# A change to a kernel

A Trainium2 kernel in Tile for eight cores. Each change is traced through the code before it is run; then its result is given, and at the end why.

## The inputs

From the reference program:

~~~python
kernel_name = 'mk_xattn_ffn_d2_seqx_r4_84fd2f'
~~~

The reference program's inputs, by name, type and shape, before any split over the cores:

~~~text
x: bfloat16 [8, 256, 256]
ctx_1024: bfloat16 [8, 256, 256]
L0_xattn_ifgate_w: bfloat16 [16, 768]
L0_xattn_ifgate_b: bfloat16 [16]
L0_xattn_outnorm_w: bfloat16 [256]
L0_ffn_w1: bfloat16 [1024, 256]
L0_ffn_b1: bfloat16 [1024]
L0_ffn_w2: bfloat16 [256, 1024]
L0_ffn_b2: bfloat16 [256]
L1_ffn_Wg: bfloat16 [256, 8]
L1_ffn_bg: bfloat16 [8]
L1_ffn_W1: bfloat16 [8, 256, 1024]
L1_ffn_b1: bfloat16 [8, 1024]
L1_ffn_W2: bfloat16 [8, 1024, 256]
L1_ffn_b2: bfloat16 [8, 256]
~~~

## The kernel

This version passes the check below. Parts that the changes do not touch are left out, as marked.

~~~python
import numpy as np
from contextlib import ExitStack
from concourse import bass, mybir
from concourse.masks import make_identity
F32 = mybir.dt.float32
BF = mybir.dt.bfloat16
H16 = mybir.dt.float16
ACT = mybir.ActivationFunctionType
OP = mybir.AluOpType
AX = mybir.AxisListType
MESH = ("core_a", "core_b", "hbm")
NEG = -30000.0
MAGIC = 1536.0
LOGF = float(np.log(np.float32(1.0 - 10 * 1e-8)))
SC = float(1.0 / np.sqrt(32.0))
LNEXP = "natural_log_exp_and_others"
def input_shard_spec():
    return {"x": (MESH, None, None), "ctx_1024": (MESH, None, None)}
def kernel(tc, ins, outs):
    nc = tc.nc
    V, S, T, G, Y = nc.vector, nc.scalar, nc.tensor, nc.gpsimd, nc.sync
    out = outs[0]
    with ExitStack() as es:
        cst = es.enter_context(tc.tile_pool(name="cst", bufs=1))
        wrk = es.enter_context(tc.tile_pool(name="wrk", bufs=1))
        rot = es.enter_context(tc.tile_pool(name="rot", bufs=2))
        psm = es.enter_context(tc.tile_pool(name="psm", bufs=6, space=bass.MemoryType.PSUM))
        psp = es.enter_context(tc.tile_pool(name="psp", bufs=2, space=bass.MemoryType.PSUM))
        def bank(dt=F32, pool=None):
            n = 512 if dt == F32 else 1024
            return (pool or psm).tile([128, n], dt, tag="b", name="bk")
        def pbank(dt=F32):
            return bank(dt, psp)
        def after(inst):
            return tc.issue_after(getattr(inst, "ins", inst))
        acl = S.preload_act_table_set(LNEXP)
        x_in = cst.tile([128, 2, 256], BF, name="x_in")
        cx = cst.tile([128, 2, 258], BF, name="cx")
        ifw = cst.tile([128, 768], BF, name="ifw")
        V.memset(ifw[:].bitcast(F32), 0.0)
        ifb = cst.tile([1, 16], BF, name="ifb")
        w1n = cst.tile([128, 8, 256], BF, name="w1n")
        rows = cst.tile([1, 2, 256], BF, name="rows")
        w2n = cst.tile([128, 2, 1024], BF, name="w2n")
        b1r = cst.tile([128, 1024], BF, name="b1r")
        wg = cst.tile([128, 2, 8], BF, name="wg")
        bg = cst.tile([1, 8], BF, name="bg")
        mb1 = cst.tile([128, 8, 8], BF, name="mb1")
        mb2 = cst.tile([128, 256], BF, name="mb2")
        W1 = cst.tile([128, 8, 2, 1024], BF, name="W1")
        W2 = cst.tile([128, 8, 8, 256], BF, name="W2")
# ... lines 52 to 64 left out
        ms.enter_context(tc.manual_schedule(engines={mybir.EngineType.PE, mybir.EngineType.Activation, mybir.EngineType.DVE, mybir.EngineType.Pool}))
        onesf = cst.tile([128, 128], F32, name="onesf")
        V.memset(onesf[:], 1.0)
        onesb = cst.tile([1, 128], BF, name="onesb")
        V.memset(onesb[:], 1.0)
        idf = cst.tile([128, 128], F32, name="idf")
        G.affine_select(out=idf[:], in_=onesf[:], pattern=[[-1, 128]], base=0, channel_multiplier=1,
                        compare_op=OP.is_equal, fill=0.0)
        idb = cst.tile([128, 128], BF, name="idb")
        V.tensor_copy(idb[:], idf[:])
        utri = cst.tile([128, 128], H16, name="utri")
        G.affine_select(out=utri[:], in_=onesf[:], pattern=[[1, 128]], base=0, channel_multiplier=-1,
                        compare_op=OP.is_ge, fill=0.0)
        def cbias(v, name):
            t = cst.tile([128, 1], F32, name=name)
            V.memset(t[:], v)
            return t
        e5 = cbias(1e-5, "e5")
        e10 = cbias(1e-10, "e10")
        one1 = cbias(1.0, "one1")
        mg15 = cbias(-15.0, "mg15")
        KS = float(np.sqrt(32e-6))
        ebd = cbias(5e-5 / SC * KS, "ebd")
        ebm = cbias(float(-np.log(SC)), "ebm")
        idh = cst.tile([128, 128], H16, name="idh")
        V.tensor_copy(idh[:], idf[:])
        onesh = cst.tile([128, 128], H16, name="onesh")
        V.tensor_copy(onesh[:], onesf[:])
        onesB = cst.tile([128, 128], BF, name="onesB")
        V.tensor_copy(onesB[:], onesf[:])
        nid = cst.tile([128, 128], H16, name="nid")
        V.tensor_scalar(out=nid[:], in0=idf[:], scalar1=-1.0, scalar2=None, op0=OP.mult)
        sel = cst.tile([128, 8], H16, name="sel")
        V.tensor_tensor(out=sel[:], in0=idh[:, 0:8], in1=idh[:, 64:72], op=OP.add)
        gspT = wrk.tile([128, 256], H16, name="gspT")
        G.memset(gspT[:].bitcast(F32), 0.0)
        Gt = wrk.tile([128, 256], H16, name="Gt")
        G.memset(Gt[:].bitcast(F32), 0.0)
        kZ = cst.tile([128, 8, 256], BF, name="kZ")
        G.memset(kZ[:].rearrange("p a b -> p (a b)").bitcast(F32), 0.0)
        mk = cst.tile([128, 256], H16, name="mk")
        G.memset(mk[:].bitcast(F32), 0.0)
        G.affine_select(out=mk[:], in_=mk[:], pattern=[[1, 256]], base=0, channel_multiplier=-1,
                        compare_op=OP.is_ge, fill=NEG)
        nbig = cst.tile([8, 256], F32, name="nbig")
        G.memset(nbig[:], -3e38)
        va = cst.tile([128, 2, 8, 33], BF, name="va")
        G.memset(va[:, :, :, 32:33], 1.0)
        G.tensor_copy(va[:, :, :, 0:32], cx[:, :, 0:256].rearrange("p n (h d) -> p n h d", h=8))
        iar = wrk.tile([128, 256], BF, name="iar")
# ... lines 115 to 118 left out
        gwb = wrk.tile([128, 2, 128], BF, name="gwb")
        G.memset(gwb[:].rearrange("p a b -> p (a b)").bitcast(F32), 0.0)
        dti = cst.tile([128, 256], F32, name="dti")
# ... lines 122 to 131 left out
        def small(nm, n=1, dt=F32):
            return wrk.tile([128, n], dt, name=nm)
        fq = []
        def fill(n=1):
            for _ in range(n):
                if fq:
                    fq.pop(0)()
        class N:
            pass
        def ternary(wn, nm_, dstv):
            fl = wn[:].rearrange("p a b -> p (a b)")
            o = N()
            o.be = cst.tile([128, 1], F32, name=nm_ + "be")
            o.ib = cst.tile([128, 1], F32, name=nm_ + "ib")
            def p1():
                o.ter = rot.tile([128, 2, 2048], BF, tag="ter", name="ter", bufs=1)
                ab_ = o.ter[:, 0]
                U16 = mybir.dt.uint16
                V.tensor_scalar(out=ab_.bitcast(U16), in0=fl.bitcast(U16), scalar1=0x7FFF, scalar2=None, op0=OP.bitwise_and)
                pt = pbank()
                for q in range(4):
                    T.matmul(pt[:], lhsT=onesB[:], rhs=ab_[:, q * 512:(q + 1) * 512], start=(q == 0), stop=(q == 3))
                jk = rot.tile([128, 512], BF, tag="jk", name="jk", bufs=1)
                S.activation(out=jk[:], in_=pt[:], func=ACT.Copy, accum_out=o.be[:])
            def p2():
                V.tensor_scalar(out=o.be[:], in0=o.be[:], scalar1=1.0 / 262144.0, scalar2=1e-5, op0=OP.mult, op1=OP.max)
                V.reciprocal(o.ib[:], o.be[:])
            def p3():
                V.tensor_scalar(out=o.ter[:, 0], in0=fl, scalar1=o.ib[:], scalar2=192.0, op0=OP.mult, op1=OP.add)
            def p4():
                V.tensor_scalar(out=o.ter[:, 1], in0=o.ter[:, 0], scalar1=193.0, scalar2=191.0, op0=OP.min, op1=OP.max)
            fq.extend([p1, p2, p3, p4])
            for q in range(4):
                def p5(q=q):
                    pt = pbank(BF)
                    for j in range(4):
                        T.transpose(pt[:, j * 128:(j + 1) * 128], o.ter[:, 1, dstv[0](q, j)], idb[:])
                    d = dstv[1](q)
                    if q % 2:
                        S.activation(out=d, in_=pt[:, 0:512], func=ACT.Copy, bias=-192.0)
                    else:
                        V.tensor_scalar(out=d, in0=pt[:, 0:512], scalar1=-192.0, scalar2=None, op0=OP.add)
                fq.append(p5)
            return o
        w1T = cst.tile([128, 2, 1024], BF, name="w1T")
        w2T = cst.tile([128, 8, 256], BF, name="w2T")
        gain = cst.tile([128, 256], F32, name="gain")
        b2b = cst.tile([128, 256], F32, name="b2b")
        def frows():
            pb = pbank()
            T.matmul(pb[:, :], lhsT=onesb[:], rhs=rows[:].rearrange("o a b -> o (a b)"), start=True, stop=True)
            S.activation(out=gain[:], in_=pb[:, 0:256], func=ACT.Identity, bias=one1[:])
            S.copy(b2b[:], pb[:, 256:512])
        def i1(q, j):
            k, f = q // 2, (q % 2) * 4 + j
            return slice(f * 256 + k * 128, f * 256 + k * 128 + 128)
        def i2(q, j):
            ft, dh = q * 2 + j // 2, j % 2
            return slice(dh * 1024 + ft * 128, dh * 1024 + ft * 128 + 128)
        t1 = ternary(w1n, "w1", (i1, lambda q: w1T[:, q // 2, (q % 2) * 512:(q % 2) * 512 + 512]))
        fq.append(frows)
        kf = cst.tile([128, 2, 256], BF, name="kf")
        dec = cst.tile([128, 256], F32, name="dec")
        cT = cst.tile([128, 2, 256], BF, name="cT")
        cTf = cT[:].rearrange("p a b -> p (a b)")
        pk = cst.tile([128, 512], F32, name="pk")
        def k1():
            V.tensor_scalar(out=pk[:], in0=cTf, scalar1=0.0, scalar2=None, op0=OP.max)
            S.activation(out=dec[:], in_=dti[:], func=ACT.Exp, scale=LOGF)
            S.activation(out=pk[:], in_=pk[:], func=ACT.Ln, bias=one1[:], scale=1.0)
            G.affine_select(out=dec[:], in_=dec[:], pattern=[[1, 256]], base=0, channel_multiplier=-1,
                            compare_op=OP.is_ge, fill=0.0)
        def k2():
            V.scalar_tensor_tensor(out=pk[:], in0=cTf, scalar=0.0, in1=pk[:], op0=OP.min, op1=OP.add)
            S.activation(out=kf[:].rearrange("p a b -> p (a b)"), in_=pk[:], func=ACT.Exp, scale=5.0)
        fq.extend([k1, k2])
        t2 = ternary(w2n, "w2", (i2, lambda q: w2T[:, q * 2:(q + 1) * 2, :].rearrange("p a b -> p (a b)")))
        mvA = wrk.tile([128, 2, 2], F32, name="mvA")
        stA = wrk.tile([128, 2, 6], F32, name="stA")
        xn = wrk.tile([128, 2, 256], BF, name="xnA")
# ... lines 212 to 215 left out
        rsA = small("rsA", 2)
        S.activation(out=rsA[:], in_=mvA[:, :, 1], func=ACT.Ln, bias=e5[:], scale=1.0)
        S.activation(out=rsA[:], in_=rsA[:], func=ACT.Exp, scale=-0.5)
        pw = pbank(BF)
        for k in range(6):
            T.transpose(pw[:, k * 128:(k + 1) * 128], ifw[:, k * 128:(k + 1) * 128], idb[:])
        ifT = cst.tile([128, 6, 16], BF, name="ifT")
        S.copy(ifT[:], pw[:, 0:768].rearrange("p (k g) -> p k g", k=6)[:, :, 0:16])
# ... lines 224 to 227 left out
        for t in range(2):
            V.tensor_scalar(out=xn[:, t, :], in0=x_in[:, t, :], scalar1=mvA[:, t, 0:1], scalar2=rsA[:, t:t + 1], op0=OP.subtract, op1=OP.mult)
        S.copy(cTf, pc[:, 0:512])
        pq = bank(BF)
        for t in range(2):
            for c in range(2):
                T.transpose(pq[:, c * 256 + t * 128:c * 256 + t * 128 + 128], xn[:, t, c * 128:(c + 1) * 128], idb[:])
        qT = wrk.tile([128, 2, 256], BF, name="qT")
        V.tensor_copy(qT[:].rearrange("p a b -> p (a b)"), pq[:, 0:512])
        pg = pbank()
        for t in range(2):
            sl = slice(t * 128, (t + 1) * 128)
            o = pg[:, t * 16:t * 16 + 16]
            T.matmul(o, lhsT=onesb[:], rhs=ifb[:], start=True, stop=False)
# ... lines 242 to 245 left out
        r = wrk.tile([128, 2, 16], F32, name="r")
        S.activation(out=r[:].rearrange("p a b -> p (a b)"), in_=pg[:, 0:32], func=ACT.Exp, scale=2.0 / 15.0)
        V.tensor_scalar(out=r[:], in0=r[:], scalar1=1.0, scalar2=None, op0=OP.add)
        V.reciprocal(r[:], r[:])
        ef = wrk.tile([128, 2, 8], F32, name="ef")
        S.activation(out=ef[:], in_=r[:, :, 8:16], func=ACT.Exp, scale=30.0, bias=mg15[:])
        L = wrk.tile([128, 2, 8], F32, name="L")
        S.activation(out=L[:], in_=ef[:], func=ACT.Ln, bias=one1[:], scale=1.0)
        ig = wrk.tile([128, 2, 8], F32, name="ig")
        V.tensor_scalar(out=ig[:], in0=r[:, :, 0:8], scalar1=-30.0, scalar2=15.0, op0=OP.mult, op1=OP.add)
        def kz(p, eng):
            src = pc[p * 32:p * 32 + 32, 0:512].rearrange("q (c s) -> q c s", c=2)
            dst = kZ[p * 32:p * 32 + 32].rearrange("q (c h) s -> q c h s", c=2)[:, :, p, :]
            (S.copy if eng is S else V.tensor_copy)(dst, src)
        kz(0, V)
        kz(1, S)
        Lh = wrk.tile([128, 2, 2, 8], H16, name="Lh")
        V.tensor_copy(Lh[:, 0], L[:])
        V.tensor_tensor(out=Lh[:, 1], in0=L[:], in1=Lh[:, 0], op=OP.subtract)
        kz(2, V)
        kz(3, S)
        pcs = pbank()
        for i in range(2):
            T.matmul(pcs[:, 0:8], lhsT=utri[:], rhs=Lh[:, i, 0, :], start=(i == 0), stop=(i == 1))
        for i in range(2):
            T.matmul(pcs[:, 8:16], lhsT=onesh[:], rhs=Lh[:, i, 0, :], start=(i == 0), stop=False)
        for i in range(2):
            T.matmul(pcs[:, 8:16], lhsT=utri[:], rhs=Lh[:, i, 1, :], start=False, stop=(i == 1))
        gs = wrk.tile([128, 2, 8], F32, name="gs")
        V.tensor_tensor(out=gs[:].rearrange("p a b -> p (a b)"), in0=ig[:].rearrange("p a b -> p (a b)"), in1=pcs[:, 0:16], op=OP.add)
        pgt = pbank()
        for t in range(2):
            T.transpose(pgt[0:8, t * 128:(t + 1) * 128], gs[:, t, :], idf[:])
        V.tensor_tensor_scan(out=Gt[0:8, :], data0=pgt[0:8, 0:256], data1=nbig[:], initial=-3e38, op0=OP.max, op1=OP.max)
        S.copy(gspT[0:8, :], pgt[0:8, 0:256])
        V.tensor_tensor(out=gspT[64:72, :], in0=pgt[0:8, 0:256], in1=gspT[0:8, :], op=OP.subtract)
        csb = wrk.tile([128, 2, 8], F32, name="csb")
        S.copy(csb[:].rearrange("p a b -> p (a b)"), pcs[:, 0:16])
        groups = [([0, 1], 0), ([2, 3], 0), ([4, 5], 0), ([6, 7], 0), ([0, 1, 2, 3], 1), ([4, 5, 6, 7], 1)]
        scs = []
        for gi, (heads, s) in enumerate(groups):
# ... lines 287 to 291 left out
            sc = wrk.tile([128, 512], BF, name=f"sc{gi}")
            if gi % 2 == 0:
                S.copy(sc[:], psc[:])
            else:
                V.tensor_copy(sc[:], psc[:])
            scs.append(sc)
        args = []
        for gi, (heads, s) in enumerate(groups):
            pa = bank()
            w = 256 if s == 0 else 128
            nh = len(heads)
            av = pa[:].rearrange("p (h w) -> p h w", w=w)
            T.matmul(av, lhsT=idh[:], rhs=mk[:, 0:w].unsqueeze(1).to_broadcast([128, nh, w]), start=True, stop=False)
            T.matmul(av, lhsT=gspT[:, s * 128:(s + 1) * 128],
                     rhs=sel[:, heads[0]:heads[-1] + 1].unsqueeze(2).to_broadcast([128, nh, w]), start=False, stop=False)
            args.append(av)
        sTs = []
        for gi, (heads, s) in enumerate(groups):
            w = 256 if s == 0 else 128
            for i, h in enumerate(heads):
                T.matmul(args[gi][:, i, :], lhsT=nid[:, h:h + 1].to_broadcast([128, 128]), rhs=Gt[:, 256 - w:256], start=False, stop=(i == len(heads) - 1))
            D = rot.tile([128, 512], BF, tag="D", name="D", bufs=3)
            S.activation(out=D[:], in_=args[gi].rearrange("p h w -> p (h w)"), func=ACT.Exp)
            sT = wrk.tile([128, len(heads), w], BF, name=f"sT{gi}")
            V.tensor_tensor(out=sT[:].rearrange("p a b -> p (a b)"), in0=scs[gi][:], in1=D[:], op=OP.mult)
            sTs.append(sT)
        pgn = pbank(H16)
        for t in range(2):
            T.transpose(pgn[:, t * 128:(t + 1) * 128], Gt[:, t * 128:(t + 1) * 128], idh[:])
        nm = wrk.tile([128, 2, 8], F32, name="nm")
        V.tensor_tensor(out=nm[:], in0=csb[:], in1=pgn[:, 0:256].rearrange("p (a b) -> p a b", a=2)[:, :, 0:8], op=OP.subtract)
        em = wrk.tile([128, 2, 8], F32, name="em")
        S.activation(out=em[:], in_=nm[:], func=ACT.Exp, bias=ebm[:], scale=1.0)
        fill(9)
        x1 = wrk.tile([128, 2, 256], F32, name="x1")
# ... lines 327 to 335 left out
        sq = wrk.tile([128, 2, 8, 32], F32, name="sqA")
        og = wrk.tile([128, 2, 8, 32], F32, name="ogA")
        d = wrk.tile([128, 2, 8], F32, name="dA")
        ss = wrk.tile([128, 2, 8], F32, name="ssA")
        for t in range(2):
            pv = pvs[t]
            S.activation(out=sq[:, t], in_=pv[:, :, 0:32], func=ACT.Square)
            V.scalar_tensor_tensor(out=d[:, t], in0=pv[:, :, 32], scalar=-1.0, in1=em[:, t, :], op0=OP.mult, op1=OP.max)
            V.tensor_tensor(out=d[:, t], in0=d[:, t], in1=pv[:, :, 32], op=OP.max)
        S.activation(out=d[:], in_=d[:], func=ACT.Square, scale=KS, bias=ebd[:])
        for t in range(2):
            V.tensor_reduce(out=ss[:, t], in_=sq[:, t], axis=AX.X, op=OP.add)
        V.tensor_tensor(out=ss[:], in0=ss[:], in1=d[:], op=OP.add)
        S.activation(out=ss[:], in_=ss[:], func=ACT.Ln, scale=1.0 / 32.0)
        S.activation(out=ss[:], in_=ss[:], func=ACT.Exp, scale=-0.5)
        for t in range(2):
            V.tensor_tensor(out=og[:, t], in0=pvs[t][:, :, 0:32], in1=gain[:].rearrange("p (h d) -> p h d", d=32), op=OP.mult)
        for t in range(2):
            V.tensor_tensor(out=og[:, t], in0=og[:, t], in1=ss[:, t].unsqueeze(2).to_broadcast([128, 8, 32]), op=OP.mult)
            V.tensor_tensor(out=x1[:, t, :], in0=og[:, t].rearrange("p h d -> p (h d)"), in1=x_in[:, t, :], op=OP.add)
        def stats2(x, nm):
            st = wrk.tile([128, 2, 6], F32, name=nm + "st")
            mv = wrk.tile([128, 2, 2], F32, name=nm + "mv")
            for t in range(2):
                V.bn_stats(out=st[:, t, :], in_=x[:, t, :])
            for t in range(2):
                V.bn_aggr(out=mv[:, t, :], in_=st[:, t, :])
            return mv
        x1b = wrk.tile([128, 2, 256], F32, name="x1b")
        xc = wrk.tile([128, 2, 256], F32, name="xc")
        MB, cB, kB, ab, iab, icB, lnB = (wrk.tile([128, 2], F32, name=n) for n in ("MB", "cB", "kB", "abB", "iab", "icB", "lnB"))
        q1 = wrk.tile([128, 2, 256], H16, name="q1")
        q1T = wrk.tile([128, 2, 2, 128], BF, name="q1T")
# ... lines 369 to 371 left out
        S.activation(out=lnB[:], in_=mv[:, :, 1], func=ACT.Ln, scale=1.0 + 1e-5, bias=e10[:])
        S.activation(out=icB[:], in_=lnB[:], func=ACT.Exp, scale=0.5)
        S.activation(out=cB[:], in_=lnB[:], func=ACT.Exp, scale=-0.5)
        gpre = S.preload_act_table_set("gelu_and_others") if False else None
        for t in range(2):
            V.tensor_scalar(out=xc[:, t, :], in0=x1[:, t, :], scalar1=mv[:, t, 0:1], scalar2=None, op0=OP.subtract)
        for t in range(2):
            V.tensor_reduce(out=MB[:, t:t + 1], in_=xc[:, t, :], axis=AX.X, op=OP.max, apply_absolute_value=True)
        V.tensor_scalar(out=MB[:], in0=MB[:], scalar1=1e-10, scalar2=1.0 / 127.0, op0=OP.max, op1=OP.mult)
# ... lines 381 to 383 left out
        V.scalar_tensor_tensor(out=iab[:], in0=kB[:], scalar=t1.ib[:], in1=icB[:], op0=OP.mult, op1=OP.mult)
        V.scalar_tensor_tensor(out=ab[:], in0=MB[:], scalar=t1.be[:], in1=cB[:], op0=OP.mult, op1=OP.mult)
        p1 = bank(H16)
# ... lines 387 to 395 left out
        V.tensor_tensor(out=iar[64:65, :], in0=pr[0:1, 0:256], in1=iar[0:1, :], op=OP.subtract)
        hh = wrk.tile([128, 2, 1024], F32, name="hh")
        am = wrk.tile([128, 2, 2], F32, name="am")
        sqa = wrk.tile([128, 2, 2], F32, name="sqa")
        phs = []
        for t in range(2):
            for n in range(2):
                ph = bank()
                for k in range(2):
                    T.matmul(ph[:], lhsT=q1T[:, t, k, :], rhs=w1T[:, k, n * 512:(n + 1) * 512], start=(k == 0), stop=False)
                phs.append(ph)
        for t in range(2):
            for n in range(2):
                T.matmul(phs[t * 2 + n][:], lhsT=iar[:, t * 128:(t + 1) * 128], rhs=b1r[:, n * 512:(n + 1) * 512], start=False, stop=True)
        for t in range(2):
            for n in range(2):
                hv = hh[:, t, n * 512:(n + 1) * 512]
                S.activation(out=hv, in_=phs[t * 2 + n][:], func=ACT.Gelu, scale=ab[:, t:t + 1])
                V.tensor_reduce(out=am[:, t, n:n + 1], in_=hv, axis=AX.X, op=OP.max, apply_absolute_value=True)
        M2, s2, c2, k2_, ab2 = (wrk.tile([128, 2], F32, name=n) for n in ("M2", "s2", "c2", "k2", "ab2"))
        q2 = wrk.tile([128, 2, 1024], H16, name="q2")
        x2 = wrk.tile([128, 2, 256], F32, name="x2")
        q2T = wrk.tile([128, 2, 8, 128], BF, name="q2T")
        fill(100)
        jkb = wrk.tile([128, 1024], BF, name="jkb")
        for t in range(2):
            S.activation(out=jkb[:], in_=hh[:, t, :], func=ACT.Square, accum_out=s2[:, t:t + 1])
        S.preload_act_table_set(LNEXP)
        S.activation(out=c2[:], in_=s2[:], func=ACT.Ln, scale=1.0 / 1024.0, bias=e5[:])
        S.activation(out=c2[:], in_=c2[:], func=ACT.Exp, scale=-0.5)
        V.tensor_tensor(out=M2[:], in0=am[:, :, 0], in1=am[:, :, 1], op=OP.max)
        V.tensor_scalar(out=M2[:], in0=M2[:], scalar1=float(1e-5 * np.sqrt(1e-5)), scalar2=1.0 / 127.0, op0=OP.max, op1=OP.mult)
        V.reciprocal(k2_[:], M2[:])
        p2s = []
        for t in range(2):
            V.tensor_scalar(out=q2[:, t], in0=hh[:, t], scalar1=k2_[:, t:t + 1], scalar2=MAGIC, op0=OP.mult, op1=OP.add)
            p2 = bank(H16)
            for j in range(8):
                T.transpose(p2[:, j * 128:(j + 1) * 128], q2[:, t, j * 128:(j + 1) * 128], idh[:])
            p2s.append(p2)
        for t in range(2):
            S.activation(out=q2T[:, t, 4:8].rearrange("p a b -> p (a b)"), in_=p2s[t][:, 512:1024], func=ACT.Copy, bias=-MAGIC)
            V.tensor_scalar(out=q2T[:, t, 0:4].rearrange("p a b -> p (a b)"), in0=p2s[t][:, 0:512], scalar1=-MAGIC, scalar2=None, op0=OP.add)
        V.scalar_tensor_tensor(out=ab2[:], in0=M2[:], scalar=t2.be[:], in1=c2[:], op0=OP.mult, op1=OP.mult)
        pys = []
        for t in range(2):
# ... lines 442 to 445 left out
        for t in range(2):
            V.scalar_tensor_tensor(out=x2[:, t, :], in0=pys[t][:, 0:256], scalar=ab2[:, t:t + 1], in1=x1b[:, t, :],
                                   op0=OP.mult, op1=OP.add)
        qf = wrk.tile([128, 2, 2, 128], BF, name="qf")
        rs_ = small("rsC", 2)
        x3 = wrk.tile([128, 2, 256], F32, name="x3")
        mv = stats2(x2, "C")
        S.activation(out=rs_[:], in_=mv[:, :, 1], func=ACT.Ln, bias=e5[:], scale=1.0)
        S.activation(out=rs_[:], in_=rs_[:], func=ACT.Exp, scale=-0.5)
        pp = wrk.tile([128, 2, 256], F32, name="pp")
        mm = wrk.tile([128, 2, 256], F32, name="mm")
        qn = wrk.tile([128, 2, 256], BF, name="qn")
# ... lines 458 to 465 left out
        for t in range(2):
# ... lines 467 to 469 left out
            if t == 0:
                V.tensor_copy(qf[:, t].rearrange("p a b -> p (a b)"), pqc[:, 0:256])
            else:
                S.copy(qf[:, t].rearrange("p a b -> p (a b)"), pqc[:, 0:256])
        p0s, C0s, pos = [], [], []
        for t in range(2):
# ... lines 476 to 479 left out
            C0 = wrk.tile([128, 256], BF, name=f"C0{t}")
# ... lines 481 to 486 left out
        for t in range(2):
            po = bank()
            for s in range(t + 1):
                T.matmul(po[:, 0:257], lhsT=C0s[t][:, s * 128:(s + 1) * 128], rhs=cx[:, s, 0:257], start=(s == 0), stop=(s == t))
            pos.append(po)
        rc = small("rc", 2)
        for t in range(2):
# ... lines 494 to 497 left out
        xT = wrk.tile([128, 2, 256], BF, name="xT")
        xTl = wrk.tile([128, 2, 256], BF, name="xTl")
        rsD = small("rsD", 2)
        xh = wrk.tile([128, 2, 256], BF, name="xh")
        xl = wrk.tile([128, 2, 256], BF, name="xl")
        xf = wrk.tile([128, 2, 256], F32, name="xf")
        mv = stats2(x3, "D")
        S.activation(out=rsD[:], in_=mv[:, :, 1], func=ACT.Ln, bias=e5[:], scale=1.0)
        S.activation(out=rsD[:], in_=rsD[:], func=ACT.Exp, scale=-0.5)
        for t in range(2):
            V.tensor_scalar(out=xh[:, t, :], in0=x3[:, t, :], scalar1=mv[:, t, 0:1], scalar2=rsD[:, t:t + 1], op0=OP.subtract, op1=OP.mult)
        for t in range(2):
            pqd = bank(BF)
# ... lines 511 to 513 left out
        mb1f = cst.tile([128, 8, 8], F32, name="mb1f")
        V.tensor_copy(mb1f[:], mb1[:])
        ob = wrk.tile([128, 2, 256], BF, name="ob")
        acc = wrk.tile([128, 2, 256], F32, name="acc")
        gw = wrk.tile([128, 2, 8], F32, name="gw")
        lg = wrk.tile([128, 2, 8], F32, name="lg")
        m8 = wrk.tile([128, 2, 8], F32, name="m8")
        df, th, wl = small("df", 2), small("thg", 2), small("wl", 2)
        ga = wrk.tile([128, 2, 8], F32, name="ga")
        gwT = wrk.tile([128, 256], BF, name="gwT")
        def gate1():
            for t in range(2):
                V.tensor_scalar(out=xf[:, t], in0=x3[:, t, :], scalar1=mv[:, t, 0:1], scalar2=rsD[:, t:t + 1], op0=OP.subtract, op1=OP.mult)
                V.tensor_tensor(out=xl[:, t, :], in0=xf[:, t], in1=xh[:, t, :], op=OP.subtract)
            pql = pbank(BF)
            for t in range(2):
                for k in range(2):
                    T.transpose(pql[:, k * 256 + t * 128:k * 256 + t * 128 + 128], xl[:, t, k * 128:(k + 1) * 128], idb[:])
            V.tensor_copy(xTl[:].rearrange("p a b -> p (a b)"), pql[:, 0:512])
        def gate2():
            pl = pbank()
            for t in range(2):
# ... lines 536 to 544 left out
            V.tensor_tensor(out=df[:], in0=m8[:, :, 0], in1=m8[:, :, 1], op=OP.subtract)
        def gate3():
            S.activation(out=th[:], in_=df[:], func=ACT.Tanh, scale=0.5)
            V.tensor_scalar(out=wl[:], in0=th[:], scalar1=-0.5, scalar2=0.5, op0=OP.mult, op1=OP.add)
            for t in range(2):
                V.tensor_scalar(out=ga[:, t, :], in0=lg[:, t, :], scalar1=m8[:, t, 0:1], scalar2=th[:, t:t + 1], op0=OP.is_ge, op1=OP.mult)
                V.tensor_scalar(out=gw[:, t, :], in0=lg[:, t, :], scalar1=m8[:, t, 1:2], scalar2=wl[:, t:t + 1], op0=OP.is_ge, op1=OP.mult)
            V.tensor_tensor(out=gw[:], in0=gw[:], in1=ga[:], op=OP.add)
            V.tensor_copy(gwb[:, :, 0:8], gw[:])
            pgw = pbank(BF)
            for t in range(2):
                T.transpose(pgw[:, t * 128:(t + 1) * 128], gwb[:, t, :], idb[:])
            V.tensor_copy(gwT[:], pgw[:, 0:256])
        def gate4():
            pbb = pbank()
            for t in range(2):
                T.matmul(pbb[:, t * 256:(t + 1) * 256], lhsT=gwT[:, t * 128:(t + 1) * 128], rhs=mb2[:], start=True, stop=True)
            V.tensor_tensor(out=acc[:].rearrange("p a b -> p (a b)"), in0=pbb[:], in1=x3[:].rearrange("p a b -> p (a b)"), op=OP.add)
        hTs = {}
        def up(e):
            hT = rot.tile([128, 8, 256], BF, tag="hT", name="hT", bufs=2)
            hTs[e] = hT
            wv = W1[:, e].rearrange("p n (q j) -> p n j q", j=8)
            for j2 in range(4):
# ... lines 569 to 573 left out
                for jj in range(2):
                    j = j2 * 2 + jj
                    S.activation(out=hT[:, j, :], in_=ph[:, jj * 256:(jj + 1) * 256], func=ACT.Gelu, bias=mb1f[:, e, j:j + 1], scale=1.0)
        def down(e):
            hT = hTs[e]
            py = pbank()
            for t in range(2):
                for j in range(8):
                    T.matmul(py[:, t * 256:(t + 1) * 256], lhsT=hT[:, j, t * 128:(t + 1) * 128], rhs=W2[:, e, j, :], start=(j == 0), stop=(j == 7))
            for t in range(2):
                dst = ob if e == 7 else acc
                V.scalar_tensor_tensor(out=dst[:, t, :], in0=py[:, t * 256:(t + 1) * 256], scalar=gw[:, t, e:e + 1], in1=acc[:, t, :],
                                       op0=OP.mult, op1=OP.add)
# ... lines 587 to 598 left out
        every = rot.tile([128, 8, 512], BF, tag="ter", name="every", bufs=1)
        obf = ob[:].rearrange("p a b -> p (a b)")
        with tc.collective(replica_groups=[list(range(8))], shared_outs=[every[:]], sems=1) as cc:
            (recv,) = cc.sems
            cc.remote_dma_broadcast_einops(every[:], obf, remote_sem=recv, repeat="R p f -> S p R f")
            cc.wait_inc(recv, 16, acquire=[every[:]])
# ... lines 605 to 608 left out
~~~

## The check

Each version is built for the chip and then run in the instruction-level simulator with its race detector on. The run must end, and the outputs must be finite and agree with the reference within bounds. A version can fail by a data race, a semaphore race, a deadlock, NaN or inf, wrong values, a read of memory that it has not written, or a refusal by the build. The simulator fills memory that was never written with NaN and refuses most reads of bytes that still belong to an earlier tile. Tile gives a tile its slot at its first write; tiles of one tag take their slots in the order in which the code first writes them, while other ready work may be reordered; a deadlock over slots is found when the kernel is built.

## Change 1, to the kernel above

~~~diff
--- before.py
+++ after.py
@@ -24,8 +24,13 @@
         cst = es.enter_context(tc.tile_pool(name="cst", bufs=1))
         wrk = es.enter_context(tc.tile_pool(name="wrk", bufs=1))
         rot = es.enter_context(tc.tile_pool(name="rot", bufs=2))
-        psm = es.enter_context(tc.tile_pool(name="psm", bufs=6, space=bass.MemoryType.PSUM))
+        psm = es.enter_context(tc.tile_pool(name="psm", bufs=5, space=bass.MemoryType.PSUM))
         psp = es.enter_context(tc.tile_pool(name="psp", bufs=2, space=bass.MemoryType.PSUM))
+        psw = es.enter_context(tc.tile_pool(name="psw", bufs=1, space=bass.MemoryType.PSUM))
+        pwarm = psw.tile([128, 512], F32, name="pwarm")
+        def warm(n):
+            for _ in range(n):
+                T.matmul(pwarm[:], lhsT=onesB[:], rhs=onesB[:, 0:1].to_broadcast([128, 512]), start=True, stop=True)
         def bank(dt=F32, pool=None):
             n = 512 if dt == F32 else 1024
             return (pool or psm).tile([128, n], dt, tag="b", name="bk")
@@ -131,47 +136,44 @@
             Y.dma_start(out=W2[:, e], in_=ins["L1_ffn_W2"][e].rearrange("(p j) d -> p j d", j=8))
         def small(nm, n=1, dt=F32):
             return wrk.tile([128, n], dt, name=nm)
-        fq = []
-        def fill(n=1):
-            for _ in range(n):
-                if fq:
-                    fq.pop(0)()
         class N:
             pass
-        def ternary(wn, nm_, dstv):
+        def ternary(wn, nm_, idx, dsts):
             fl = wn[:].rearrange("p a b -> p (a b)")
             o = N()
             o.be = cst.tile([128, 1], F32, name=nm_ + "be")
             o.ib = cst.tile([128, 1], F32, name=nm_ + "ib")
-            def p1():
+            cs = cst.tile([128, 1], F32, name=nm_ + "cs")
+            def absv():
+                U16 = mybir.dt.uint16
                 o.ter = rot.tile([128, 2, 2048], BF, tag="ter", name="ter", bufs=1)
-                ab_ = o.ter[:, 0]
-                U16 = mybir.dt.uint16
-                V.tensor_scalar(out=ab_.bitcast(U16), in0=fl.bitcast(U16), scalar1=0x7FFF, scalar2=None, op0=OP.bitwise_and)
-                pt = pbank()
-                for q in range(4):
-                    T.matmul(pt[:], lhsT=onesB[:], rhs=ab_[:, q * 512:(q + 1) * 512], start=(q == 0), stop=(q == 3))
-                jk = rot.tile([128, 512], BF, tag="jk", name="jk", bufs=1)
-                S.activation(out=jk[:], in_=pt[:], func=ACT.Copy, accum_out=o.be[:])
-            def p2():
-                V.tensor_scalar(out=o.be[:], in0=o.be[:], scalar1=1.0 / 262144.0, scalar2=1e-5, op0=OP.mult, op1=OP.max)
+                V.tensor_scalar(out=o.ter[:, 0].bitcast(U16), in0=fl.bitcast(U16), scalar1=0x7FFF, scalar2=None, op0=OP.bitwise_and)
+            def colsum():
+                o.pt = pbank()
+                for q in range(16):
+                    T.matmul(o.pt[:, 0:1], lhsT=o.ter[:, 0, q * 128:(q + 1) * 128], rhs=onesB[:, 0:1], start=(q == 0), stop=(q == 15))
+            def total(eng):
+                (S.copy if eng is S else V.tensor_copy)(cs[:], o.pt[:, 0:1])
+                T.matmul(o.pt[:, 1:2], lhsT=onesf[:], rhs=cs[:], start=True, stop=True)
+            def beta():
+                V.tensor_scalar(out=o.be[:], in0=o.pt[:, 1:2], scalar1=1.0 / 262144.0, scalar2=1e-5, op0=OP.mult, op1=OP.max)
                 V.reciprocal(o.ib[:], o.be[:])
-            def p3():
+            def rnd():
                 V.tensor_scalar(out=o.ter[:, 0], in0=fl, scalar1=o.ib[:], scalar2=192.0, op0=OP.mult, op1=OP.add)
-            def p4():
-                V.tensor_scalar(out=o.ter[:, 1], in0=o.ter[:, 0], scalar1=193.0, scalar2=191.0, op0=OP.min, op1=OP.max)
-            fq.extend([p1, p2, p3, p4])
-            for q in range(4):
-                def p5(q=q):
-                    pt = pbank(BF)
-                    for j in range(4):
-                        T.transpose(pt[:, j * 128:(j + 1) * 128], o.ter[:, 1, dstv[0](q, j)], idb[:])
-                    d = dstv[1](q)
-                    if q % 2:
-                        S.activation(out=d, in_=pt[:, 0:512], func=ACT.Copy, bias=-192.0)
-                    else:
-                        V.tensor_scalar(out=d, in0=pt[:, 0:512], scalar1=-192.0, scalar2=None, op0=OP.add)
-                fq.append(p5)
+            def clip(eng):
+                eng.tensor_scalar(out=o.ter[:, 1], in0=o.ter[:, 0], scalar1=193.0, scalar2=191.0, op0=OP.min, op1=OP.max)
+            def tr(q):
+                pt = pbank(BF)
+                for j in range(8):
+                    T.transpose(pt[:, j * 128:(j + 1) * 128], o.ter[:, 1, idx(q, j)], idb[:])
+                return pt
+            def ev(q, h, pt, eng):
+                d, src = dsts(q * 2 + h), pt[:, h * 512:(h + 1) * 512]
+                if eng is S:
+                    S.activation(out=d, in_=src, func=ACT.Copy, bias=-192.0)
+                else:
+                    V.tensor_scalar(out=d, in0=src, scalar1=-192.0, scalar2=None, op0=OP.add)
+            o.absv, o.colsum, o.total, o.beta, o.rnd, o.clip, o.tr, o.ev = absv, colsum, total, beta, rnd, clip, tr, ev
             return o
         w1T = cst.tile([128, 2, 1024], BF, name="w1T")
         w2T = cst.tile([128, 8, 256], BF, name="w2T")
@@ -182,30 +184,18 @@
             T.matmul(pb[:, :], lhsT=onesb[:], rhs=rows[:].rearrange("o a b -> o (a b)"), start=True, stop=True)
             S.activation(out=gain[:], in_=pb[:, 0:256], func=ACT.Identity, bias=one1[:])
             S.copy(b2b[:], pb[:, 256:512])
-        def i1(q, j):
-            k, f = q // 2, (q % 2) * 4 + j
+        def i1(k, f):
             return slice(f * 256 + k * 128, f * 256 + k * 128 + 128)
         def i2(q, j):
-            ft, dh = q * 2 + j // 2, j % 2
+            ft, dh = q * 4 + j // 2, j % 2
             return slice(dh * 1024 + ft * 128, dh * 1024 + ft * 128 + 128)
-        t1 = ternary(w1n, "w1", (i1, lambda q: w1T[:, q // 2, (q % 2) * 512:(q % 2) * 512 + 512]))
-        fq.append(frows)
+        t1 = ternary(w1n, "w1", i1, lambda q: w1T[:, q // 2, (q % 2) * 512:(q % 2) * 512 + 512])
+        t2 = ternary(w2n, "w2", i2, lambda q: w2T[:, q * 2:(q + 1) * 2, :].rearrange("p a b -> p (a b)"))
         kf = cst.tile([128, 2, 256], BF, name="kf")
         dec = cst.tile([128, 256], F32, name="dec")
         cT = cst.tile([128, 2, 256], BF, name="cT")
         cTf = cT[:].rearrange("p a b -> p (a b)")
         pk = cst.tile([128, 512], F32, name="pk")
-        def k1():
-            V.tensor_scalar(out=pk[:], in0=cTf, scalar1=0.0, scalar2=None, op0=OP.max)
-            S.activation(out=dec[:], in_=dti[:], func=ACT.Exp, scale=LOGF)
-            S.activation(out=pk[:], in_=pk[:], func=ACT.Ln, bias=one1[:], scale=1.0)
-            G.affine_select(out=dec[:], in_=dec[:], pattern=[[1, 256]], base=0, channel_multiplier=-1,
-                            compare_op=OP.is_ge, fill=0.0)
-        def k2():
-            V.scalar_tensor_tensor(out=pk[:], in0=cTf, scalar=0.0, in1=pk[:], op0=OP.min, op1=OP.add)
-            S.activation(out=kf[:].rearrange("p a b -> p (a b)"), in_=pk[:], func=ACT.Exp, scale=5.0)
-        fq.extend([k1, k2])
-        t2 = ternary(w2n, "w2", (i2, lambda q: w2T[:, q * 2:(q + 1) * 2, :].rearrange("p a b -> p (a b)")))
         mvA = wrk.tile([128, 2, 2], F32, name="mvA")
         stA = wrk.tile([128, 2, 6], F32, name="stA")
         xn = wrk.tile([128, 2, 256], BF, name="xnA")
@@ -216,6 +206,7 @@
         rsA = small("rsA", 2)
         S.activation(out=rsA[:], in_=mvA[:, :, 1], func=ACT.Ln, bias=e5[:], scale=1.0)
         S.activation(out=rsA[:], in_=rsA[:], func=ACT.Exp, scale=-0.5)
+        warm(3)
         pw = pbank(BF)
         for k in range(6):
             T.transpose(pw[:, k * 128:(k + 1) * 128], ifw[:, k * 128:(k + 1) * 128], idb[:])
@@ -228,12 +219,18 @@
         for t in range(2):
             V.tensor_scalar(out=xn[:, t, :], in0=x_in[:, t, :], scalar1=mvA[:, t, 0:1], scalar2=rsA[:, t:t + 1], op0=OP.subtract, op1=OP.mult)
         S.copy(cTf, pc[:, 0:512])
+        S.activation(out=dec[:], in_=dti[:], func=ACT.Exp, scale=LOGF)
+        G.affine_select(out=dec[:], in_=dec[:], pattern=[[1, 256]], base=0, channel_multiplier=-1,
+                        compare_op=OP.is_ge, fill=0.0)
+        warm(1)
         pq = bank(BF)
         for t in range(2):
             for c in range(2):
                 T.transpose(pq[:, c * 256 + t * 128:c * 256 + t * 128 + 128], xn[:, t, c * 128:(c + 1) * 128], idb[:])
         qT = wrk.tile([128, 2, 256], BF, name="qT")
         V.tensor_copy(qT[:].rearrange("p a b -> p (a b)"), pq[:, 0:512])
+        V.tensor_scalar(out=pk[:], in0=cTf, scalar1=0.0, scalar2=None, op0=OP.max)
+        t1.absv()
         pg = pbank()
         for t in range(2):
             sl = slice(t * 128, (t + 1) * 128)
@@ -245,6 +242,9 @@
                 T.matmul(o, lhsT=qT[:, c, sl], rhs=ifT[:, c, :], start=False, stop=(c == 1))
         r = wrk.tile([128, 2, 16], F32, name="r")
         S.activation(out=r[:].rearrange("p a b -> p (a b)"), in_=pg[:, 0:32], func=ACT.Exp, scale=2.0 / 15.0)
+        t1.colsum()
+        warm(4)
+        S.activation(out=pk[:], in_=pk[:], func=ACT.Ln, bias=one1[:], scale=1.0)
         V.tensor_scalar(out=r[:], in0=r[:], scalar1=1.0, scalar2=None, op0=OP.add)
         V.reciprocal(r[:], r[:])
         ef = wrk.tile([128, 2, 8], F32, name="ef")
@@ -257,6 +257,7 @@
             src = pc[p * 32:p * 32 + 32, 0:512].rearrange("q (c s) -> q c s", c=2)
             dst = kZ[p * 32:p * 32 + 32].rearrange("q (c h) s -> q c h s", c=2)[:, :, p, :]
             (S.copy if eng is S else V.tensor_copy)(dst, src)
+        t1.total(S)
         kz(0, V)
         kz(1, S)
         Lh = wrk.tile([128, 2, 2, 8], H16, name="Lh")
@@ -276,9 +277,13 @@
         pgt = pbank()
         for t in range(2):
             T.transpose(pgt[0:8, t * 128:(t + 1) * 128], gs[:, t, :], idf[:])
+        V.scalar_tensor_tensor(out=pk[:], in0=cTf, scalar=0.0, in1=pk[:], op0=OP.min, op1=OP.add)
+        S.activation(out=kf[:].rearrange("p a b -> p (a b)"), in_=pk[:], func=ACT.Exp, scale=5.0)
+        warm(2)
         V.tensor_tensor_scan(out=Gt[0:8, :], data0=pgt[0:8, 0:256], data1=nbig[:], initial=-3e38, op0=OP.max, op1=OP.max)
         S.copy(gspT[0:8, :], pgt[0:8, 0:256])
         V.tensor_tensor(out=gspT[64:72, :], in0=pgt[0:8, 0:256], in1=gspT[0:8, :], op=OP.subtract)
+        t1.beta()
         csb = wrk.tile([128, 2, 8], F32, name="csb")
         S.copy(csb[:].rearrange("p a b -> p (a b)"), pcs[:, 0:16])
         groups = [([0, 1], 0), ([2, 3], 0), ([4, 5], 0), ([6, 7], 0), ([0, 1, 2, 3], 1), ([4, 5, 6, 7], 1)]
@@ -295,7 +300,11 @@
             else:
                 V.tensor_copy(sc[:], psc[:])
             scs.append(sc)
-        args = []
+        t1.rnd()
+        t1.clip(V)
+        t2.absv()
+        frows()
+        sTs = []
         for gi, (heads, s) in enumerate(groups):
             pa = bank()
             w = 256 if s == 0 else 128
@@ -304,17 +313,16 @@
             T.matmul(av, lhsT=idh[:], rhs=mk[:, 0:w].unsqueeze(1).to_broadcast([128, nh, w]), start=True, stop=False)
             T.matmul(av, lhsT=gspT[:, s * 128:(s + 1) * 128],
                      rhs=sel[:, heads[0]:heads[-1] + 1].unsqueeze(2).to_broadcast([128, nh, w]), start=False, stop=False)
-            args.append(av)
-        sTs = []
-        for gi, (heads, s) in enumerate(groups):
-            w = 256 if s == 0 else 128
             for i, h in enumerate(heads):
-                T.matmul(args[gi][:, i, :], lhsT=nid[:, h:h + 1].to_broadcast([128, 128]), rhs=Gt[:, 256 - w:256], start=False, stop=(i == len(heads) - 1))
+                T.matmul(av[:, i, :], lhsT=nid[:, h:h + 1].to_broadcast([128, 128]), rhs=Gt[:, 256 - w:256], start=False, stop=(i == len(heads) - 1))
             D = rot.tile([128, 512], BF, tag="D", name="D", bufs=3)
-            S.activation(out=D[:], in_=args[gi].rearrange("p h w -> p (h w)"), func=ACT.Exp)
+            S.activation(out=D[:], in_=pa[:], func=ACT.Exp)
             sT = wrk.tile([128, len(heads), w], BF, name=f"sT{gi}")
             V.tensor_tensor(out=sT[:].rearrange("p a b -> p (a b)"), in0=scs[gi][:], in1=D[:], op=OP.mult)
             sTs.append(sT)
+        t2.colsum()
+        t2.total(S)
+        t2.beta()
         pgn = pbank(H16)
         for t in range(2):
             T.transpose(pgn[:, t * 128:(t + 1) * 128], Gt[:, t * 128:(t + 1) * 128], idh[:])
@@ -322,7 +330,9 @@
         V.tensor_tensor(out=nm[:], in0=csb[:], in1=pgn[:, 0:256].rearrange("p (a b) -> p a b", a=2)[:, :, 0:8], op=OP.subtract)
         em = wrk.tile([128, 2, 8], F32, name="em")
         S.activation(out=em[:], in_=nm[:], func=ACT.Exp, bias=ebm[:], scale=1.0)
-        fill(9)
+        t2.rnd()
+        t2.clip(G)
+        wt = [t1.tr(0), t1.tr(1)]
         x1 = wrk.tile([128, 2, 256], F32, name="x1")
         pvs = []
         for t in range(2):
@@ -342,12 +352,20 @@
             S.activation(out=sq[:, t], in_=pv[:, :, 0:32], func=ACT.Square)
             V.scalar_tensor_tensor(out=d[:, t], in0=pv[:, :, 32], scalar=-1.0, in1=em[:, t, :], op0=OP.mult, op1=OP.max)
             V.tensor_tensor(out=d[:, t], in0=d[:, t], in1=pv[:, :, 32], op=OP.max)
+        t1.ev(0, 0, wt[0], S)
+        t1.ev(0, 1, wt[0], S)
         S.activation(out=d[:], in_=d[:], func=ACT.Square, scale=KS, bias=ebd[:])
+        t1.ev(1, 0, wt[1], S)
         for t in range(2):
             V.tensor_reduce(out=ss[:, t], in_=sq[:, t], axis=AX.X, op=OP.add)
         V.tensor_tensor(out=ss[:], in0=ss[:], in1=d[:], op=OP.add)
         S.activation(out=ss[:], in_=ss[:], func=ACT.Ln, scale=1.0 / 32.0)
         S.activation(out=ss[:], in_=ss[:], func=ACT.Exp, scale=-0.5)
+        t1.ev(1, 1, wt[1], S)
+        wt = [t2.tr(0), t2.tr(1)]
+        warm(4)
+        t2.ev(0, 0, wt[0], S)
+        t2.ev(0, 1, wt[0], S)
         for t in range(2):
             V.tensor_tensor(out=og[:, t], in0=pvs[t][:, :, 0:32], in1=gain[:].rearrange("p (h d) -> p h d", d=32), op=OP.mult)
         for t in range(2):
@@ -372,7 +390,10 @@
         S.activation(out=lnB[:], in_=mv[:, :, 1], func=ACT.Ln, scale=1.0 + 1e-5, bias=e10[:])
         S.activation(out=icB[:], in_=lnB[:], func=ACT.Exp, scale=0.5)
         S.activation(out=cB[:], in_=lnB[:], func=ACT.Exp, scale=-0.5)
-        gpre = S.preload_act_table_set("gelu_and_others") if False else None
+        t2.ev(1, 0, wt[1], S)
+        t2.ev(1, 1, wt[1], S)
+        S.preload_act_table_set("gelu_and_others")
+        warm(4)
         for t in range(2):
             V.tensor_scalar(out=xc[:, t, :], in0=x1[:, t, :], scalar1=mv[:, t, 0:1], scalar2=None, op0=OP.subtract)
         for t in range(2):
@@ -404,38 +425,58 @@
                 for k in range(2):
                     T.matmul(ph[:], lhsT=q1T[:, t, k, :], rhs=w1T[:, k, n * 512:(n + 1) * 512], start=(k == 0), stop=False)
                 phs.append(ph)
-        for t in range(2):
             for n in range(2):
                 T.matmul(phs[t * 2 + n][:], lhsT=iar[:, t * 128:(t + 1) * 128], rhs=b1r[:, n * 512:(n + 1) * 512], start=False, stop=True)
-        for t in range(2):
-            for n in range(2):
-                hv = hh[:, t, n * 512:(n + 1) * 512]
-                S.activation(out=hv, in_=phs[t * 2 + n][:], func=ACT.Gelu, scale=ab[:, t:t + 1])
-                V.tensor_reduce(out=am[:, t, n:n + 1], in_=hv, axis=AX.X, op=OP.max, apply_absolute_value=True)
+        warm(6)
         M2, s2, c2, k2_, ab2 = (wrk.tile([128, 2], F32, name=n) for n in ("M2", "s2", "c2", "k2", "ab2"))
         q2 = wrk.tile([128, 2, 1024], H16, name="q2")
         x2 = wrk.tile([128, 2, 256], F32, name="x2")
         q2T = wrk.tile([128, 2, 8, 128], BF, name="q2T")
-        fill(100)
         jkb = wrk.tile([128, 1024], BF, name="jkb")
+        C2 = float(1e-5 * np.sqrt(1e-5))
+        def amax(t, n):
+            V.tensor_reduce(out=am[:, t, n:n + 1], in_=hh[:, t, n * 512:(n + 1) * 512], axis=AX.X, op=OP.max, apply_absolute_value=True)
+        def mx(t, i):
+            c1 = slice(t, t + 1)
+            if i == 0:
+                V.tensor_tensor(out=M2[:, c1], in0=am[:, t, 0:1], in1=am[:, t, 1:2], op=OP.max)
+            elif i == 1:
+                V.tensor_scalar(out=M2[:, c1], in0=M2[:, c1], scalar1=C2, scalar2=1.0 / 127.0, op0=OP.max, op1=OP.mult)
+            else:
+                V.reciprocal(k2_[:, c1], M2[:, c1])
+        def quant(t):
+            V.tensor_scalar(out=q2[:, t], in0=hh[:, t], scalar1=k2_[:, t:t + 1], scalar2=MAGIC, op0=OP.mult, op1=OP.add)
+            p2 = bank(H16)
+            for j in range(8):
+                T.transpose(p2[:, j * 128:(j + 1) * 128], q2[:, t, j * 128:(j + 1) * 128], idh[:])
+            return p2
+        def qev(t, h, p2):
+            V.tensor_scalar(out=q2T[:, t, h * 4:h * 4 + 4].rearrange("p a b -> p (a b)"), in0=p2[:, h * 512:(h + 1) * 512], scalar1=-MAGIC, scalar2=None, op0=OP.add)
+        for t in range(2):
+            for n in range(2):
+                S.activation(out=hh[:, t, n * 512:(n + 1) * 512], in_=phs[t * 2 + n][:], func=ACT.Gelu, scale=ab[:, t:t + 1])
         for t in range(2):
             S.activation(out=jkb[:], in_=hh[:, t, :], func=ACT.Square, accum_out=s2[:, t:t + 1])
         S.preload_act_table_set(LNEXP)
         S.activation(out=c2[:], in_=s2[:], func=ACT.Ln, scale=1.0 / 1024.0, bias=e5[:])
         S.activation(out=c2[:], in_=c2[:], func=ACT.Exp, scale=-0.5)
-        V.tensor_tensor(out=M2[:], in0=am[:, :, 0], in1=am[:, :, 1], op=OP.max)
-        V.tensor_scalar(out=M2[:], in0=M2[:], scalar1=float(1e-5 * np.sqrt(1e-5)), scalar2=1.0 / 127.0, op0=OP.max, op1=OP.mult)
-        V.reciprocal(k2_[:], M2[:])
-        p2s = []
-        for t in range(2):
-            V.tensor_scalar(out=q2[:, t], in0=hh[:, t], scalar1=k2_[:, t:t + 1], scalar2=MAGIC, op0=OP.mult, op1=OP.add)
-            p2 = bank(H16)
-            for j in range(8):
-                T.transpose(p2[:, j * 128:(j + 1) * 128], q2[:, t, j * 128:(j + 1) * 128], idh[:])
-            p2s.append(p2)
-        for t in range(2):
-            S.activation(out=q2T[:, t, 4:8].rearrange("p a b -> p (a b)"), in_=p2s[t][:, 512:1024], func=ACT.Copy, bias=-MAGIC)
-            V.tensor_scalar(out=q2T[:, t, 0:4].rearrange("p a b -> p (a b)"), in0=p2s[t][:, 0:512], scalar1=-MAGIC, scalar2=None, op0=OP.add)
+        amax(0, 0)
+        amax(0, 1)
+        mx(0, 0)
+        amax(1, 0)
+        mx(0, 1)
+        mx(0, 2)
+        amax(1, 1)
+        p2a = quant(0)
+        mx(1, 0)
+        mx(1, 1)
+        mx(1, 2)
+        warm(2)
+        p2b = quant(1)
+        qev(0, 0, p2a)
+        qev(0, 1, p2a)
+        qev(1, 0, p2b)
+        qev(1, 1, p2b)
         V.scalar_tensor_tensor(out=ab2[:], in0=M2[:], scalar=t2.be[:], in1=c2[:], op0=OP.mult, op1=OP.mult)
         pys = []
         for t in range(2):
@@ -446,6 +487,7 @@
         for t in range(2):
             V.scalar_tensor_tensor(out=x2[:, t, :], in0=pys[t][:, 0:256], scalar=ab2[:, t:t + 1], in1=x1b[:, t, :],
                                    op0=OP.mult, op1=OP.add)
+        warm(4)
         qf = wrk.tile([128, 2, 2, 128], BF, name="qf")
         rs_ = small("rsC", 2)
         x3 = wrk.tile([128, 2, 256], F32, name="x3")
@@ -471,6 +513,7 @@
                 V.tensor_copy(qf[:, t].rearrange("p a b -> p (a b)"), pqc[:, 0:256])
             else:
                 S.copy(qf[:, t].rearrange("p a b -> p (a b)"), pqc[:, 0:256])
+        warm(2)
         p0s, C0s, pos = [], [], []
         for t in range(2):
             p0 = bank()
@@ -489,6 +532,7 @@
             for s in range(t + 1):
                 T.matmul(po[:, 0:257], lhsT=C0s[t][:, s * 128:(s + 1) * 128], rhs=cx[:, s, 0:257], start=(s == 0), stop=(s == t))
             pos.append(po)
+        warm(9)
         rc = small("rc", 2)
         for t in range(2):
             V.tensor_scalar(out=rc[:, t:t + 1], in0=pos[t][:, 256:257], scalar1=1e-8, scalar2=None, op0=OP.add)
@@ -504,6 +548,7 @@
         mv = stats2(x3, "D")
         S.activation(out=rsD[:], in_=mv[:, :, 1], func=ACT.Ln, bias=e5[:], scale=1.0)
         S.activation(out=rsD[:], in_=rsD[:], func=ACT.Exp, scale=-0.5)
+        S.preload_act_table_set("gelu_and_others")
         for t in range(2):
             V.tensor_scalar(out=xh[:, t, :], in0=x3[:, t, :], scalar1=mv[:, t, 0:1], scalar2=rsD[:, t:t + 1], op0=OP.subtract, op1=OP.mult)
         for t in range(2):
~~~

### Trace

1. Inventory of the hunks, in order.
 - Pools: `psm` goes from 6 to 5 banks; new `psw` holds `pwarm`; `warm(n)` writes `pwarm` from `onesB`.
 - `ternary`: the `fq` closures become named methods. New `cs` [128,1] F32; `o.pt` is a `pbank()` kept across calls; `o.ter` keeps `tag="ter"`, `bufs=1`.
 - `i1`, `i2`, `t1`, `t2`, `k1`, `k2`: transposes are now 8 per bank, and the kf/dec code is inlined.
 - Phase A: `warm`, `dec`, `pk`, `t1.absv`, `t1.colsum`, `t1.total(S)`, then `kf`, `t1.beta`.
 - Groups: `t1.rnd`, `t1.clip(V)`, `t2.absv`, `frows` come before a merged group loop; `t2.colsum/total/beta` come after it.
 - Then `t2.rnd`, `t2.clip(G)`, `t1.tr` twice, evictions `t1.ev`, `t2.tr` twice, `t2.ev`.
 - FFN: the Gelu, amax, quantisation and eviction order is changed per t.
 - Tail: more `warm` calls and a table preload.

2. PSUM count. `psm` 5 + `psp` 2 + `psw` 1 = 8 banks of 2 KiB, which is all the Trainium skill's PSUM page gives per partition. `pwarm` is [128,512] F32 = 2048 bytes, one bank. It is written only by TensorE and never read, so no other engine meets it there. The sum fits.

3. `warm` operands. `onesB` is filled by `V.tensor_copy(onesB[:], onesf[:])` long before the first `warm(3)`. The closure resolves the name at call time. The moving operand is a step-0 broadcast of 512 columns, within one bank. Nothing fails there.

4. The new sum. `colsum` does 16 matmuls with `lhsT` = 128 columns of |w| and `rhs` = one column of ones, giving column sums in `o.pt[:, 0:1]`. q=0 starts the group, q=7 accumulates, q=15 stops it. `total` copies that to `cs` and multiplies by `onesf` into `o.pt[:, 1:2]`. Does `start=True` on column 1 harm column 0? It clears bits, not data, and column 0 is already finished and copied. The sum over all 262144 elements lands in every partition. The values hold.

5. Transpose indices. `i1(q, j)` is now called with q=k in 0..1 and j=f in 0..7: q=0, j=0 gives slice 0:128; q=1, j=7 gives 7*256+128 = 1920:2048. `ev(q, h)` writes `dsts(q*2+h)`, so q=1, h=1 gives dsts(3) = `w1T[:, 1, 512:1024]`. For `i2`, q=1, j=7 gives ft=7, dh=1, slice 1920:2048. Both match the former layout. A BF16 bank of 1024 elements holds 8 transposes exactly.

6. Order on the engines. The kernel enters `tc.manual_schedule(engines={...PE, ...Activation, ...DVE, ...Pool})` before all this code. Read by its name and its engine list, these four queues keep the written order. The line creating `ms` is left out and is not guessed at. Hence a tile that waits for a slot blocks everything written after it on that engine.

7. Slots of `psp`, tag `b`, two of them. `pg` is freed by the `S.activation` that writes `r`. `t1.colsum()` then writes `t1.pt`, and its last reader is `t1.beta()` on DVE. `pcs = pbank()` comes next, and its last reader is `S.copy(csb..., pcs[:, 0:16])`. Then `pgt = pbank()` is first written by `T.transpose(pgt[0:8, ...], gs...)`. Can either older tile be freed by then? `pc` was allocated in left-out lines, but whichever pool it uses, `t1.pt` and `pcs` are both live here.

8. Follow that. Freeing `t1.pt` needs `t1.beta`, written on DVE after `V.tensor_tensor_scan(... data0=pgt[0:8, 0:256] ...)` and after the `gspT[64:72]` subtraction, which both read `pgt`. Freeing `pcs` needs the `csb` copy, written on ScalarE after `S.copy(gspT[0:8, :], pgt[0:8, 0:256])`. So `pgt` waits for a slot whose release sits behind a reader of `pgt` on either queue. In written order this is a closed cycle, with three live tiles on two slots. In the old code `p1`, the holder of `pt`, ran only from `fill(9)`, after these tiles, so the count never reached three.

9. A second place: `ter`, one slot. `t1.absv` takes it, and `t1.rnd` and `t1.clip(V)` fill it. `t2.absv()` makes a new `ter` tile and writes it on DVE before the group loop. The slot is free only after the last reader of t1's tile, the transposes of `t1.tr(1)`. Those are written on PE after `t2.colsum()`, whose matmuls read t2's tile, which `t2.absv` has not yet written. Thus `t2.absv` (DVE) waits for `t1.tr` (PE), behind `t2.colsum` (PE), which waits for `t2.absv`. This cycle needs only PE kept in written order.

10. Could data be overwritten instead? Tile tracks the slot release on all accessors of the older tile, so `t2.absv` waits rather than writing over t1's rounded weights. The failure is a wait, not a race or wrong values.

11. Remaining places. `t2.clip(G)` works on SBUF only, so GpSimd meets no PSUM. `wt = [t1.tr(0), t1.tr(1)]` uses both `psp` slots, and ScalarE evictions free them before `t2.tr(0)` needs one. The merged group loop uses one `pa` at a time, released by the Exp. Four `phs` banks fit in five. `M2` columns are written by `mx(t, 0)` and then `mx(t, 1)` before `ab2` reads them, and `k2_[:, t]` precedes `quant(t)`. `dec` is written before its Pool `affine_select`, and `kf` follows `pk`. No earlier fault shows.

12. Weighing. Two independent slot cycles stand: three live `psp` tiles for two banks at `pgt`, and the single `ter` slot between `t2.absv` and `t1.tr`. Both hold on every run when the listed engines keep written order, and the first is met earliest. The forecast is a slot deadlock, most likely reported at build. The only doubt is whether the scheduler could move `t1.beta` or `t1.tr` forward despite the manual schedule.

Verdict before the run: it deadlocks (chance of passing: 5 in 100).

### Result

The version deadlocked.

~~~text
concourse.bass_interp.DeadlockException: Deadlock detected!
Tile bk_340 (needed by I-341, InstMatmult from kernel.py::279) is waiting for a slot of tag 'b' of pool 'psp' (bufs=2); all of that tag's slots are held by bk_292, bk_331.
If the tiles on a line above must be live at the same time, raise bufs= for their tag or give some of them another tag.
Core 0, ins I-342, InstMatmult from kernel.py::279 deadlocked waiting for instruction I-341, InstMatmult from kernel.py::279 to start in instruction I-342
Core 0, ins I-345, InstMatmult from kernel.py::33 deadlocked waiting for instruction I-342, InstMatmult from kernel.py::279 to start in instruction I-345
Core 0, ins I-346, InstMatmult from kernel.py::33 deadlocked waiting for instruction I-345, InstMatmult from kernel.py::33 to start in instruction I-346
Core 0, ins I-347, InstTensorScalarPtr from kernel.py::283 deadlocked waiting for instruction I-342, InstMatmult from kernel.py::279 to complete in instruction I-347
Core 0, ins I-347, InstTensorScalarPtr from kernel.py::283 deadlocked waiting for instruction I-341, InstMatmult from kernel.py::279 to complete in instruction I-347
Core 0, ins I-348, InstTensorCopy from kernel.py::284 deadlocked waiting for instruction I-342, InstMatmult from kernel.py::279 to complete in instruction I-348
Core 0, ins I-348, InstTensorCopy from kernel.py::284 deadlocked waiting for instruction I-341, InstMatmult from kernel.py::279 to complete in instruction I-348
Core 0, ins I-348, InstTensorCopy from kernel.py::284 deadlocked waiting for instruction I-347, InstTensorScalarPtr from kernel.py::283 to complete in instruction I-348
Core 0, ins I-349, InstTensorTensor from kernel.py::285 deadlocked waiting for instruction I-342, InstMatmult from kernel.py::279 to complete in instruction I-349
Core 0, ins I-349, InstTensorTensor from kernel.py::285 deadlocked waiting for instruction I-348, Inst
~~~

## Trying a fix

Steps 7 and 8 hold: bk_340 is `pgt`, I-341 its first transpose; bk_292 and bk_331 are `t1.pt` and `pcs`. The message is cut. Repair: `t1.beta()` before `pcs`; for step 9, |w| goes in `w1T`/`w2T` and `ter` is taken in `rnd`.

~~~diff
--- before.py
+++ after.py
@@ -139,5 +139,5 @@
         class N:
             pass
-        def ternary(wn, nm_, idx, dsts):
+        def ternary(wn, nm_, idx, dsts, wT):
             fl = wn[:].rearrange("p a b -> p (a b)")
             o = N()
@@ -145,12 +145,12 @@
             o.ib = cst.tile([128, 1], F32, name=nm_ + "ib")
             cs = cst.tile([128, 1], F32, name=nm_ + "cs")
+            ab_ = wT[:].rearrange("p a b -> p (a b)")
             def absv():
                 U16 = mybir.dt.uint16
-                o.ter = rot.tile([128, 2, 2048], BF, tag="ter", name="ter", bufs=1)
-                V.tensor_scalar(out=o.ter[:, 0].bitcast(U16), in0=fl.bitcast(U16), scalar1=0x7FFF, scalar2=None, op0=OP.bitwise_and)
+                V.tensor_scalar(out=ab_.bitcast(U16), in0=fl.bitcast(U16), scalar1=0x7FFF, scalar2=None, op0=OP.bitwise_and)
             def colsum():
                 o.pt = pbank()
                 for q in range(16):
-                    T.matmul(o.pt[:, 0:1], lhsT=o.ter[:, 0, q * 128:(q + 1) * 128], rhs=onesB[:, 0:1], start=(q == 0), stop=(q == 15))
+                    T.matmul(o.pt[:, 0:1], lhsT=ab_[:, q * 128:(q + 1) * 128], rhs=onesB[:, 0:1], start=(q == 0), stop=(q == 15))
             def total(eng):
                 (S.copy if eng is S else V.tensor_copy)(cs[:], o.pt[:, 0:1])
@@ -160,4 +160,5 @@
                 V.reciprocal(o.ib[:], o.be[:])
             def rnd():
+                o.ter = rot.tile([128, 2, 2048], BF, tag="ter", name="ter", bufs=1)
                 V.tensor_scalar(out=o.ter[:, 0], in0=fl, scalar1=o.ib[:], scalar2=192.0, op0=OP.mult, op1=OP.add)
             def clip(eng):
@@ -190,6 +191,6 @@
             ft, dh = q * 4 + j // 2, j % 2
             return slice(dh * 1024 + ft * 128, dh * 1024 + ft * 128 + 128)
-        t1 = ternary(w1n, "w1", i1, lambda q: w1T[:, q // 2, (q % 2) * 512:(q % 2) * 512 + 512])
-        t2 = ternary(w2n, "w2", i2, lambda q: w2T[:, q * 2:(q + 1) * 2, :].rearrange("p a b -> p (a b)"))
+        t1 = ternary(w1n, "w1", i1, lambda q: w1T[:, q // 2, (q % 2) * 512:(q % 2) * 512 + 512], w1T)
+        t2 = ternary(w2n, "w2", i2, lambda q: w2T[:, q * 2:(q + 1) * 2, :].rearrange("p a b -> p (a b)"), w2T)
         kf = cst.tile([128, 2, 256], BF, name="kf")
         dec = cst.tile([128, 256], F32, name="dec")
@@ -266,4 +267,5 @@
         kz(2, V)
         kz(3, S)
+        t1.beta()
         pcs = pbank()
         for i in range(2):
@@ -284,5 +286,4 @@
         S.copy(gspT[0:8, :], pgt[0:8, 0:256])
         V.tensor_tensor(out=gspT[64:72, :], in0=pgt[0:8, 0:256], in1=gspT[0:8, :], op=OP.subtract)
-        t1.beta()
         csb = wrk.tile([128, 2, 8], F32, name="csb")
         S.copy(csb[:].rearrange("p a b -> p (a b)"), pcs[:, 0:16])
@@ -331,7 +332,7 @@
         em = wrk.tile([128, 2, 8], F32, name="em")
         S.activation(out=em[:], in_=nm[:], func=ACT.Exp, bias=ebm[:], scale=1.0)
+        wt = [t1.tr(0), t1.tr(1)]
         t2.rnd()
         t2.clip(G)
-        wt = [t1.tr(0), t1.tr(1)]
         x1 = wrk.tile([128, 2, 256], F32, name="x1")
         pvs = []
~~~

With `t1.beta()` before `pcs`, the slot of `t1.pt` is free for `pgt`. `t2.absv` no longer takes `ter`, and `t2.rnd` waits only for transposes written before it. No tile is added; each |w| is read by `colsum` before the evictions overwrite it. The main risk is in left-out lines: should `pvs` use `pbank`, `wt` would hold both banks. They are likely `psm` tiles, so a pass is expected. Chance of passing: 80 in 100.

The patched version passed the check.

The run confirms that the patched version builds and passes in the simulator; it was not run on a chip. The patch cures the fault. The change's plan stays, but DVE now runs `t1.beta()` before it writes `gs`, and waits for `t1.tr(1)` before `t2.rnd`. The pass agrees with the guess that `pvs` does not need `psp`, without showing those left-out lines. The `ter` edits were not tested apart from the `t1.beta()` move.

## Why change 1 failed

A tile waits while all slots of its tag are held, as the message says. By the name and the engine list of the `tc.manual_schedule` line, a release cannot pass what is written before it on its own engine. Here `t1.beta()` on DVE and the `csb` copy on ScalarE, the releases of the two held tiles, each stand behind a reader of `pgt`. The earlier kernel also used `pcs = pbank()` and `pgt = pbank()`, but `p1` and its bank sat in `fq`, and the first printed call to it is `fill(9)`, later.

On a chip. The build stops while the instructions are being ordered, so no program exists and nothing reaches a chip.

The trace in hindsight. The forecast was right; steps 7 and 8 decided it. Step 6 read the manual schedule's effect from its name; the chain of waits to start, I-345 on I-342, agrees for TensorE, and the printed message is cut off before it reaches the two releases on DVE and ScalarE. Step 7 left `pc` open, and the two held tiles are explained without it.

Step 9's second cycle, `t2.absv` against `t1.tr` over the single `ter` slot, follows from the code, but no run shows it: the build stopped at the first, and the patch mended both together. The patched version lacks it, since `t2` takes `ter` only in `t2.rnd`, written after `t1.tr(1)`.

To carry over. When work moves in a manually scheduled kernel, count the tiles of each tag live at each first write. Where all slots are held, check that at least one of them can be released without anything that needs the waiting tile, whether through the written order of an engine or through a data wait. A later release may stand behind such a reader: the `csb` copy still does in the patched version, where `pgt` takes the slot of `t1.pt`.
